# A change to a kernel

A Trainium2 kernel in raw Bass. Each change is traced through the code before it is run; then its result is given, and at the end why.

## The inputs

From the reference program:

~~~python
kernel_name = 'mk_decoder_postln_d1_seqx_r8_77d78c'
~~~

The reference program's inputs, by name, type and shape:

~~~text
x: float32 [64, 128, 128]
ctx_1024: float32 [64, 77, 128]
L0_attn_W_in: float32 [128, 512]
L0_attn_conv_w: float32 [256, 4]
L0_attn_conv_b: float32 [256]
L0_attn_W_x: float32 [256, 96]
L0_attn_W_dt: float32 [64, 256]
L0_attn_b_dt: float32 [256]
L0_attn_A_log: float32 [256, 16]
L0_attn_D: float32 [256]
L0_attn_W_out: float32 [256, 128]
L0_xattn_Wq: float32 [128, 128]
L0_xattn_Wk: float32 [128, 128]
L0_xattn_Wv: float32 [128, 128]
L0_xattn_gru_wih: float32 [384, 128]
L0_xattn_gru_whh: float32 [384, 128]
L0_xattn_gru_bih: float32 [384]
L0_xattn_gru_bhh: float32 [384]
L0_xattn_slot_norm_w: float32 [128]
L0_xattn_input_norm_w: float32 [128]
L0_ffn_Wr: float32 [128, 8]
L0_ffn_br: float32 [8]
L0_ffn_W1: float32 [8, 128, 512]
L0_ffn_W2: float32 [8, 512, 128]
~~~

## The kernel

This version passes the check below. Parts that the changes do not touch are left out, as marked.

~~~python
from contextlib import ExitStack
import concourse.bass as bass
from concourse import mybir
ALU = mybir.AluOpType
ACT = mybir.ActivationFunctionType
F32 = mybir.dt.float32
BF16 = mybir.dt.bfloat16
I32 = mybir.dt.int32
AX_X = mybir.AxisListType.X
P = 128
GB = 4
T = GB * P
HUGE = 1.0e30
LN_EPS = 1e-5
RMS_EPS = 1e-6
ROWS = 256
XROW = P + 2
# ... lines 18 to 21 left out
def need(eng, sem, value):
    if isinstance(value, int) and value <= 0:
        return
    eng.wait_ge(sem, value)
def hold(eng, sem, value, passed):
    eng.wait_ge(sem, value)
    eng.sem_inc(passed, 1)
def places(nc, stage):
    def sb(name, shape, dt=F32):
        return stage.enter_context(nc.sbuf_tensor(name, shape, dt))
    def psum(name, shape, dt=F32):
        return stage.enter_context(nc.psum_tensor(name, shape, dt))
    def sem(name):
        return stage.enter_context(nc.semaphore(name))
    return sb, psum, sem
def build_program(nc, t, out):
    x, ctx_in = t["x"], t["ctx_1024"]
    B, L, D = x.shape
# ... lines 40 to 43 left out
    NG = B // GB
    NT = B * L
    assert L == P and D == P and C == 2 and R + 2 * NS == 96 and T == 512 and NG % 2 == 0
    NE = t["L0_ffn_Wr"].shape[1]
    xs = nc.dram_tensor("sorted_x", [NE * NT + SPARE, XROW], F32).ap()
    with ExitStack() as stack:
        ident = stack.enter_context(nc.sbuf_tensor("ident", [P, P], F32))
        base = stack.enter_context(nc.sbuf_tensor("base", [P, NE], F32))
        base_start = stack.enter_context(nc.sbuf_tensor("base_start", [P, NE], F32))
        e_index = stack.enter_context(nc.sbuf_tensor("e_index", [P, NE], F32))
# ... lines 54 to 62 stand in the diff
            x1T = first_two.enter_context(nc.sbuf_tensor("x1T", [P, NT], F32))
            whhT = first_two.enter_context(nc.sbuf_tensor("whhT", [P, 3 * P], F32))
            kq_rows = nc.dram_tensor("kq_rows", [NG, P, GB * M], F32).ap()
            vw_rows = nc.dram_tensor("vw_rows", [NG, GB * M, 3 * P], F32).ap()
            kq_stored = first_two.enter_context(nc.semaphore("kq_stored"))
            vw_stored = first_two.enter_context(nc.semaphore("vw_stored"))
            made = whhT, kq_rows, vw_rows, kq_stored, vw_stored
            with ExitStack() as stage:
                mamba_stage(nc, t, *places(nc, stage), x1T, ident, made, NG, NS, C, R)
            with ExitStack() as stage:
                slot_stage(nc, t, *places(nc, stage), x1T, ident, made, xs, pieces, base, base_start, e_index, NG)
        with ExitStack() as stage:
            expert_stage(nc, t, *places(nc, stage), ident, xs, pieces, base, base_start, e_index, out)
def mamba_stage(nc, t, sb, psum, sem, x1T, ident, made, NG, NS, C, R):
# ... lines 77 to 81 left out
    RING = 4
# ... lines 83 to 166 left out
    u_full = sem("unit_full")
    u_read = sem("unit_read")
# ... lines 169 to 175 left out
    BANK = {"P": 0, "K": 1, "V0": 0, "V1": 0, "V2": 0, "xT": 1, "z0": 1, "xb0": 0, "xb1": 1, "z1": 0, "dbl": 1, "dt0": 0, "dt1": 1, "out": 0, "var": 1}
    ACT_PRE = ["xT", "xb0", "xb1", "dbl", "relu0", "abs0", "relu1", "abs1", "exp", "ln"]
    ACT_TAIL = ["cent", "sq", "lnv", "rstd"]
# ... lines 179 to 208 left out
    def _(sp):
# ... lines 210 to 230 left out
        def load_ctx(g):
            need(sp, u_full, unit("P", g - 1))
            sp.dma_start(ctx[:], t["ctx_1024"][g * GB:(g + 1) * GB].rearrange("b m d -> m b d")).then_inc(ctx_loaded, 16)
        def store_kq(g):
            sp.wait_ge(u_read, unit("K", g))
            sp.dma_start(kq_rows[g], kq_out[:]).then_inc(kq_stored, 16)
        def store_vw(g):
            sp.wait_ge(u_read, unit("V1", g))
            sp.dma_start(vw_rows[g, 0:2 * P].rearrange("(k p) f -> p k f", p=P), vw_out[:, 0:2]).then_inc(vw_stored, 16)
        def store_vw_rest(g):
            sp.wait_ge(u_read, unit("V2", g))
# ... lines 242 to 287 left out
    def _(pool):
        pool.memset(ident[:], 0.0).then_inc(consts_pool, 1)
        pool.memset(all_one[:], 1.0).then_inc(consts_pool, 1)
        pool.memset(eps_col[:], LN_EPS).then_inc(consts_pool, 1)
# ... lines 292 to 294 left out
        def prepare(g, par, name):
            if name == "dt":
                pool.wait_ge(act_pre, apre("ln", g))
                pool.tensor_tensor(dt[:, par], relu[:], softp[:], ALU.add).then_inc(pool_pre, 1)
            if name == "dtx":
                need(pool, pool_pre, ppre("dt", g))
                pool.wait_ge(act_pre, apre("xb1", g))
                pool.tensor_tensor(dtx[:, par], dt[:, par], xb[:], ALU.mult).then_inc(pool_pre, 1)
            if name == "first":
                pool.wait_ge(pool_pre, ppre("dtx", g))
                pool.sem_inc(pool_done, 1)
                pool.memset(dt[:, par].rearrange("p c (b l) -> p (c b) l", l=P)[:, :, 0:1], HUGE).then_inc(pool_pre, 1)
        def feed(g, par, n):
# ... lines 308 to 312 left out
            pool.tensor_tensor(inp[:, n % RING], dtx[:, par], over_c(b_rows[:, slot, n % 2]), ALU.mult).then_inc(pool_fed, 1)
# ... lines 314 to 316 left out
        def group(g, par, first, last):
            for n in range(NS):
# ... lines 319 to 327 left out
                pool.tensor_tensor(hc[:, n % RING], state[:, n % RING], over_c(c_rows[:, slot, n % 2]), ALU.mult).then_inc(hc_ready, 1)
# ... lines 329 to 337 left out
    def _(act):
# ... lines 339 to 346 left out
        def prepare(g, par, name):
            c = int(name[-1]) if name[-1] in "01" else 0
            if name == "xT":
                act.wait_ge(misc_full, misc("xT", g))
                act.copy(x_slot(g), ps_misc[BANK["xT"]][:]).then_inc(act_pre, 1)
# ... lines 352 to 360 left out
            if name == "dbl":
                act.wait_ge(misc_full, misc("dbl", g))
                need(act, bc_stored, 16 * g)
                act.copy(xdbl[:], ps_misc[BANK["dbl"]][0:XW]).then_inc(act_pre, 1)
# ... lines 365 to 383 left out
        def centred(g):
            act.wait_ge(tail_full, after(2, 0, g))
            need(act, x1_ready, g)
            act.copy(cent[:], ps_misc[BANK["out"]][:]).then_inc(act_tail, 1)
# ... lines 388 to 394 left out
        def read_unit(g, name):
            act.wait_ge(u_full, unit(name, g))
            bank = ps_misc[BANK[name]]
            if name == "P":
                act.copy(ctxT[:], bank[:, 0:GB * M]).then_inc(u_read, 1)
            elif name == "K":
                need(act, kq_stored, 16 * g)
                act.activation(kq_out[:], bank[:, 0:GB * M], ACT.Copy, scale=w_slot[:, 0:1]).then_inc(u_read, 1)
            else:
                k = int(name[1])
                need(act, vw_stored, 32 * g)
                act.copy(vw_out[0:UNIT_ROWS[k], k], bank[0:UNIT_ROWS[k], 0:3 * P]).then_inc(u_read, 1)
# ... lines 407 to 412 left out
        def copy_b(g, n):
# ... lines 414 to 416 left out
            act.copy(ps_b[:], b_rows[:, slot, n % 2]).then_inc(b_copied, 1)
# ... lines 418 to 424 left out
        act.copy(wihT, ps_y[:, 0, 0:3 * P]).then_inc(s_copied, 1)
        act.wait_ge(s_made, 2)
        act.copy(whhT[:], ps_y[:, 1, 0:3 * P]).then_inc(s_copied, 1)
# ... lines 428 to 469 left out
    def _(dve):
        dve.wait_ge(w_loaded, 16 * NW)
        dve.wait_ge(consts_pool, 4)
        for k in range(KW):
            dve.tensor_tensor(w_conv[:, k], w_in[:, 0:C * P], conv_row[:, :, k], ALU.mult).then_inc(w_scaled, 1)
        dve.tensor_scalar_add(centre[:], ident[:], -1.0 / P).then_inc(w_scaled, 1)
        for c in range(C):
            dve.tensor_scalar(d_diag[:, c], ident[:], d_col[:, c:c + 1], None, ALU.mult).then_inc(w_scaled, 1)
        dve.wait_ge(w_scaled, KW + 3)
        dve.tensor_reduce(w_mean[:], w_out[:], AX_X, ALU.add).then_inc(w_scaled, 1)
# ... lines 480 to 482 left out
        for c in range(C):
            dve.tensor_scalar(w_out[:, c], w_out[:, c], w_mean[:, c:c + 1], None, ALU.subtract).then_inc(w_scaled, 1)
        def gated(g):
# ... lines 486 to 488 left out
            dve.tensor_tensor(yz[:], ps_y[:], sz[:], ALU.mult).then_inc(yz_ready, 1)
        def normed(g):
            dve.wait_ge(act_tail, atail("rstd", g))
            dve.tensor_tensor(x_slot(g), cent[:], ps_misc[BANK["var"]][:], ALU.mult).then_inc(x1_ready, 1)
        def feed(g, par, n):
# ... lines 494 to 497 left out
            dve.tensor_tensor(inp[:, n % RING], dtx[:, par], over_c(ps_b[:]), ALU.mult).then_inc(dve_fed, 1)
        def scan(g, par, n, c):
# ... lines 500 to 507 left out
            dve.tensor_tensor_scan(state[:, n % RING, c], ps_da[u % DA_RING][:], inp[:, n % RING, c], 0.0, ALU.mult, ALU.add).then_inc(state_ready, 1)
# ... lines 509 to 525 left out
    def _(pe):
        pe.wait_ge(consts_pool, 4)
        def fill_misc(g, par, name):
            bank = ps_misc[BANK[name]]
# ... lines 530 to 550 left out
            if name in ("dt0", "dt1"):
                c = int(name[2])
                pe.wait_ge(act_pre, apre("dbl", g))
                if c == 0:
                    need(pe, u_read, unit("P", g - 1))
                ins = pe.matmul(bank[:], w_dt[:, c * P:(c + 1) * P], xdbl[0:R], start=True, stop=True)
            ins.then_inc(misc_full, 1)
        def fill_z(g, c, last):
# ... lines 559 to 562 left out
            else:
                pe.wait_ge(u_read, unit("K", g))
            pe.matmul(ps_misc[BANK[f"z{c}"]][:], w_in[:, (C + c) * P:(C + c + 1) * P], x_slot(g), start=True, stop=True).then_inc(z_full, 1)
        def project(g, last):
# ... lines 567 to 569 left out
            elif g == NG - 1:
                pe.wait_ge(u_read, unit("V2", g))
            else:
                pe.wait_ge(u_read, unit("P", g + 1))
            bank = ps_misc[BANK["out"]]
            for c in range(C):
                pe.matmul(bank[:], w_out[:, c], yz[:, c], start=c == 0, stop=False)
            pe.matmul(bank[:], centre[:], x_slot(g), start=False, stop=True).then_inc(tail_full, 1)
# ... lines 578 to 584 left out
        def fill_unit(g, name, last):
            bank = ps_misc[BANK[name]]
            if name == "P":
                pe.wait_ge(ctx_loaded, 16 * g + 16)
                if last:
                    pe.wait_ge(u_read, unit("V2", g - 1))
                else:
                    pe.wait_ge(act_pre, apre("xb0", g + 1))
                for b in range(GB):
                    ins = pe.transpose(bank[:, b * M:(b + 1) * M], ctx[:, b], ident[0:M, 0:M])
            elif name == "K":
                pe.wait_ge(u_read, unit("P", g))
# ... lines 597 to 600 left out
                ins = pe.matmul(bank[:, 0:GB * M], kq_w[:], ctxT[:], start=True, stop=True)
            else:
# ... lines 603 to 605 left out
                else:
                    pe.wait_ge(u_read, unit(f"V{k - 1}", g))
                ins = pe.matmul(bank[0:UNIT_ROWS[k], 0:3 * P], ctxT[:, k * P:k * P + UNIT_ROWS[k]], vw_w[:], start=True, stop=True)
            ins.then_inc(u_full, 1)
# ... lines 610 to 658 left out
ITERS = 3
def slot_stage(nc, t, sb, psum, sem, x1T, ident, made, xs, pieces, base, base_start, e_index, NG):
    M = t["ctx_1024"].shape[1]
    NQ = NG // 2
    SCALE = float(P) ** -0.5
    RING = 8
    row, dest_f, dest, scattered, last_dest, last_rows = pieces
    whhT, kq_rows, vw_rows, kq_stored, vw_stored = made
    NE = t["L0_ffn_Wr"].shape[1]
    CAP = (xs.shape[0] - SPARE) // NE
    PER = CAP // (NQ * P)
    assert PER * NQ * P == CAP and SPARE == 2 * PER * P
    xs_pages = xs[0:NE * CAP].rearrange("(e q p r) d -> q p e (r d)", e=NE, q=NQ, p=P)
    xs_spare = xs[NE * CAP:].rearrange("(h p r) d -> p h (r d)", h=2, p=P)
    FOUR = 4
    units = [(q * FOUR + k, j) for q in range(NG // FOUR) for j in range(ITERS) for k in range(FOUR)]
    place_of = {unit: n for n, unit in enumerate(units)}
    N = len(units)
    ROUND = FOUR * ITERS
    ready = {}
    for g in range(NG):
# ... lines 680 to 685 stand in the diff
    ctx_r = sb("ctx_r", [M, RING, GB])
    kq = sb("kq", [P, RING, GB * M])
    vw = sb("vw", [M, RING, GB, 3 * P])
    bih = sb("bih", [P, 3])
    bhh = sb("bhh", [P, 3])
    bias = sb("bias", [P, 3])
    ones = sb("ones", [P, P])
    mean_one = sb("mean_one", [P, 1])
    m_half = sb("m_half", [P, GB])
# ... lines 695 to 716 left out
    res2 = [sb(f"res2_{k}", [P, T]) for k in range(2)]
    pad_rows = sb("pad_rows", [P, PER, XROW])
    w_r = sb("w_r", [P, NE])
    w_rows = sb("w_rows", [P, P + NE])
    b_r = sb("b_r", [P, NE])
    not_after = sb("not_after", [P, P])
    carry = sb("carry", [P, NE, GB])
    ids = sb("ids", [P, 2, GB])
    tok = [sb(f"tok{k}", [P, GB, P + NE]) for k in range(2)]
    lg = [sb(f"lg{k}", [P, GB, NE]) for k in range(2)]
    route = [sb(f"route{k}", [P, GB, NE]) for k in range(2)]
    top = [sb(f"top{k}", [P, GB]) for k in range(2)]
# ... lines 729 to 731 left out
    upto = [sb(f"upto{k}", [P, NE, GB]) for k in range(2)]
    place = [sb(f"place{k}", [P, NE, GB]) for k in range(2)]
    stats2 = [sb(f"stats2_{k}", [P, GB, 6]) for k in range(2)]
    mv2 = [sb(f"mv2_{k}", [P, GB, 2]) for k in range(2)]
    rstd2 = [sb(f"rstd2_{k}", [P, GB]) for k in range(2)]
    ps_s = psum("ps_s", [P, T])
    ps_rs = psum("ps_rs", [P, T])
    ps_d = psum("ps_d", [P, T])
    ps_r = psum("ps_r", [P, T])
    ps_z = psum("ps_z", [P, T])
    ps_hn = psum("ps_hn", [P, T])
# ... lines 743 to 751 stand in the diff
    INVERSE = ["rse", "rser"]
    STATE = ["keep", "mix", "h"]
    w_in_place = sem("slot_w_loaded")
    const2 = sem("const2")
# ... lines 756 to 766 left out
    u_full = sem("u_full")
    counted = sem("counted")
# ... lines 769 to 772 left out
    r_read = sem("r_read")
    z_read = sem("z_read")
    new_read = sem("new_read")
    u_read = sem("u_read")
    routed = sem("routed")
    meaned = sem("meaned")
    maxima_made = sem("maxima_made")
# ... lines 780 to 784 left out
    state_made = sem("state_made")
    moments_made = sem("moments_made")
    choice_made = sem("choice_made")
    ranks_made = sem("ranks_made")
# ... lines 789 to 795 stand in the diff
    dest_cast = sem("dest_cast")
    padded = sem("padded")
    spare_padded = sem("spare_padded")
    ctx_loaded = [sem(f"ctx_loaded{k}") for k in range(2)]
# ... lines 800 to 803 left out
    passed2 = [sem(f"passed2_{k}") for k in range(2)]
    def ev(names, name, n):
        return after(len(names), names.index(name), n)
    def live(n):
        return 0 <= n < N
    def post(n, late):
        return ready.get(n - late)
    def h_in(n):
        g, j = units[n]
        return x1T[:, g * T:(g + 1) * T] if j == 0 else h[g % RING][:]
    def wait_h(eng, n):
        g, j = units[n]
        if j > 0:
            eng.wait_ge(state_made, ev(STATE, "h", place_of[g, j - 1]))
# ... lines 818 to 832 stand in the diff
    blk = block.__enter__()
    @blk.sync
    def _(sp):
        sp.wait_ge(kq_stored, 16 * NG)
        sp.wait_ge(vw_stored, 32 * NG)
        def load_ctx(g):
            need(sp, ctx_sumsq[g % 2], g // 2 * GB)
            sp.dma_start(ctx[:, g % 2], t["ctx_1024"][g * GB:(g + 1) * GB].rearrange("b m d -> m b d")).then_inc(ctx_loaded[g % 2], 16)
        def load_kq(g):
            sp.dma_start(kq[:, g % RING], kq_rows[g]).then_inc(kq_loaded[g % RING], 16)
        def load_vw(g):
            sp.dma_start(vw[:, g % RING], vw_rows[g].rearrange("(b m) f -> m b f", m=M)).then_inc(vw_loaded[g % RING], 16)
        load_kq(0)
        load_ctx(0)
        for dst, src in [
            (w_r[:], t["L0_ffn_Wr"]),
            (bih[:], t["L0_xattn_gru_bih"].rearrange("(j p) -> p j", p=P)),
            (bhh[:], t["L0_xattn_gru_bhh"].rearrange("(j p) -> p j", p=P)),
            (b_r[:], t["L0_ffn_br"].rearrange("(o e) -> o e", o=1).broadcast_to([P, NE])),
        ]:
            sp.dma_start(dst, src, allow_slow_non_contiguous=True).then_inc(w_in_place, 16)
# ... lines 854 to 865 stand in the diff
        sp.wait_ge(const2, 18)
# ... lines 867 to 873 stand in the diff
        sp.wait_ge(padded, 16)
        clear_page(1)
        for g in range(RING, NG):
            load_ctx(g)
            sp.wait_ge(xn_full, place_of[g - RING, ITERS - 1] + 1)
            load_kq(g)
            load_vw(g)
# ... lines 881 to 884 left out
        for q in range(NQ - 2, NQ):
# ... lines 886 to 888 left out
    def _(pool):
        pool.memset(ones[:], 1.0).then_inc(const2, 1)
        pool.memset(mean_one[:], 1.0 / P).then_inc(const2, 1)
        pool.memset(m_half[:], -0.5).then_inc(const2, 1)
        pool.memset(carry[:], 1.0).then_inc(const2, 1)
        pool.memset(pad_rows[:], 0.0).then_inc(const2, 1)
        pool.iota(e_index[:], pattern=[[1, NE]], base=0, channel_multiplier=0, allow_small_or_imprecise_dtypes=True).then_inc(const2, 1)
        pool.iota(base[:], pattern=[[CAP, NE]], base=0, channel_multiplier=0, allow_small_or_imprecise_dtypes=True).then_inc(const2, 1)
        pool.iota(base_start[:], pattern=[[CAP, NE]], base=0, channel_multiplier=0, allow_small_or_imprecise_dtypes=True).then_inc(const2, 1)
        for k in range(2):
            pool.iota(ids[:, k], pattern=[[P, GB]], base=k * T, channel_multiplier=1, allow_small_or_imprecise_dtypes=True).then_inc(const2, 1)
# ... lines 900 to 906 left out
        pool.affine_select(out=not_after[:], in_=not_after[:], compare_op=ALU.is_gt, fill=-1.0, base=0,
                           pattern=[[1, P]], channel_multiplier=-1).then_inc(const2, 1)
        pool.wait_ge(const2, 18)
        def root_ctx(g):
            k, turn = g % 2, g // 2
            hold(pool, ctx_sumsq[k], turn * GB + GB, passed2[1])
            if g >= RING:
                hold(pool, weighed, place_of[g - RING, ITERS - 1] + 1, passed2[1])
            pool.tensor_scalar_add(ctx_r[:, g % RING], ctx_ss[:, k], RMS_EPS).then_inc(ctx_root[k], 1)
            hold(pool, ctx_root[k], 2 * turn + 1, passed2[1])
            pool.tensor_tensor(ctx_r[:, g % RING], ctx_r[:, g % RING], m_half[0:M], ALU.pow).then_inc(ctx_root[k], 1)
        def root(n):
            pool.wait_ge(meaned, n + 1)
            pool.tensor_tensor(rs[n % 2][:], ms[n % 2][:], m_half[:], ALU.pow).then_inc(rooted, 1)
        def halve(n):
            wait_h(pool, n)
            need(pool, state_made, ev(STATE, "keep", n - 2))
# ... lines 924 to 930 stand in the diff
        def logits(g):
            k = g % 2
            hold(pool, moments_made, ev(MOMENTS, "mv", g), passed2[1])
            pool.tensor_scalar_add(rstd2[k][:], mv2[k][:, :, 1], LN_EPS).then_inc(logits_made, 1)
            hold(pool, logits_made, ev(LOGITS, "veps", g), passed2[1])
            need(pool, routed, g - 1)
            pool.tensor_tensor(rstd2[k][:], rstd2[k][:], m_half[:], ALU.pow).then_inc(logits_made, 1)
            hold(pool, logits_made, ev(LOGITS, "rstd", g), passed2[1])
# ... lines 939 to 944 stand in the diff
            for b in range(GB):
                ins = pool.tensor_scalar(row[k][:, b, 0:P], tok[k][:, b, 0:P], mv2[k][:, b, 0:1], rstd2[k][:, b:b + 1], ALU.subtract, ALU.mult)
            ins.then_inc(rows_done, 1)
        def labels(g):
            k = g % 2
            hold(pool, choice_made, ev(CHOICE, "top", g), passed2[1])
            pool.tensor_scalar(row[k][:, :, P], top[k][:], 0.5, 0.5, ALU.mult, ALU.add).then_inc(labels_made, 1)
            pool.tensor_copy(row[k][:, :, P + 1], ids[:, k]).then_inc(labels_made, 1)
# ... lines 953 to 969 stand in the diff
            if live(n):
# ... lines 971 to 994 stand in the diff
    @blk.scalar
    def _(act):
        def sum_ctx(g, batches):
            k, turn = g % 2, g // 2
            act.wait_ge(ctx_loaded[k], 16 * turn + 16)
            need(act, ctx_root[k], 2 * turn)
            for b in batches:
                act.activation(ctx_sq[:, k, b], ctx[:, k, b], ACT.Square, scale=SCALE, accum_out=ctx_ss[:, k, b:b + 1]).then_inc(ctx_sumsq[k], 1)
# ... lines 1003 to 1006 left out
        def copy_scores(n):
            act.wait_ge(scores_full, n + 1)
            act.copy(sc[n % 2][:], ps_s[0:M]).then_inc(scored, 1)
        def exps(n):
            g, j = units[n]
            p = n % 2
            act.wait_ge(maxima_made, ev(MAXIMA, "nmx", n))
# ... lines 1014 to 1020 left out
        def gate_r(n):
            act.wait_ge(r_full, n + 1)
            act.activation(tr[:], ps_r[:], ACT.Tanh, bias=bias[:, 0:1], scale=0.5).then_inc(r_read, 1)
        def gate_z(n):
            act.wait_ge(z_full, n + 1)
            need(act, state_made, ev(STATE, "mix", n - 1))
            act.activation(tz[:], ps_z[:], ACT.Tanh, bias=bias[:, 1:2], scale=0.5).then_inc(z_read, 1)
        def gate_new(n):
# ... lines 1029 to 1044 stand in the diff
            if live(n - 3):
                gate_new(n - 3)
            if live(n):
                copy_scores(n)
# ... lines 1049 to 1065 stand in the diff
            for g, batches in ctx_parts(n):
                sum_ctx(g, batches)
    @blk.vector
    def _(dve):
# ... lines 1070 to 1072 left out
        def maxima(n):
            g, j = units[n]
# ... lines 1075 to 1077 left out
            dve.tensor_tensor(sc[p][:], sc[p][:], ps_rs[0:M], ALU.mult).then_inc(maxima_made, 1)
            hold(dve, maxima_made, ev(MAXIMA, "s", n), passed2[0])
            dve.reduce_max(mx[p][:], sc[p][:].rearrange("m (b s) -> m b s", b=GB), AX_X).then_inc(maxima_made, 1)
            dve.wait_ge(maxima_made, ev(MAXIMA, "mx", n))
            if j == 0:
                hold(dve, ctx_root[g % 2], 2 * (g // 2) + 2, passed2[0])
            dve.scalar_tensor_tensor(nmx[p][:], mx[p][:], -1.0, ctx_r[:, g % RING], ALU.mult, ALU.mult).then_inc(maxima_made, 1)
        def normaliser(n):
            g, j = units[n]
# ... lines 1087 to 1089 left out
            dve.wait_ge(inverse_made, ev(INVERSE, "rse", n))
            dve.tensor_tensor(rser[p][:], rse[p][0:M], ctx_r[:, g % RING], ALU.mult).then_inc(inverse_made, 1)
# ... lines 1092 to 1094 left out
        def weights(n):
            p = n % 2
            dve.wait_ge(share_full, n + 1)
            dve.wait_ge(inverse_made, ev(INVERSE, "rser", n))
            for b in range(GB):
                s = slice(b * P, (b + 1) * P)
                ins = dve.scalar_tensor_tensor(at[p][:, s], ex[p][0:M, s], rser[p][:, b:b + 1], ps_d[0:M, s], ALU.mult, ALU.mult)
            ins.then_inc(weighed, 1)
        def reset(n):
            dve.wait_ge(hn_read, n + 1)
            dve.wait_ge(r_read, n + 1)
            dve.scalar_tensor_tensor(rh[:], tr[:], 1.0, hnb[:], ALU.add, ALU.mult).then_inc(reset_done, 1)
        def new_in(n):
            dve.wait_ge(reset_done, n + 1)
            dve.wait_ge(xn_full, n + 1)
            dve.tensor_tensor(pre[:], rh[:], ps_xn[:], ALU.add).then_inc(pre_done, 1)
        def kept(n):
            dve.wait_ge(z_read, n + 1)
            dve.wait_ge(halved, n + 1)
            dve.scalar_tensor_tensor(keep[:], tz[:], 1.0, half[n % 2][:], ALU.add, ALU.mult).then_inc(state_made, 1)
        def mixed(n):
            dve.wait_ge(new_read, n + 1)
            dve.scalar_tensor_tensor(mix[:], tz[:], 1.0, nn[:], ALU.subtract, ALU.mult).then_inc(state_made, 1)
        def new_h(n):
            g, j = units[n]
            dve.wait_ge(state_made, ev(STATE, "mix", n))
# ... lines 1121 to 1130 stand in the diff
            for b in range(GB):
                ins = dve.bn_stats(stats2[k][:, b], tok[k][:, b, 0:P])
            ins.then_inc(moments_made, 1)
            hold(dve, moments_made, ev(MOMENTS, "stats", g), passed2[0])
            for b in range(GB):
                ins = dve.bn_aggr(mv2[k][:, b], stats2[k][:, b])
            ins.then_inc(moments_made, 1)
        def over_e(ap):
# ... lines 1139 to 1151 stand in the diff
            need(dve, labels_made, ev(LABELS, "gate", g - 2))
            dve.reduce_max(top[k][:], route[k][:], AX_X).then_inc(choice_made, 1)
            hold(dve, choice_made, ev(CHOICE, "top", g), passed2[0])
            dve.tensor_tensor(cand[k][:], route[k][:], over_e(top[k][:]), ALU.is_lt).then_inc(choice_made, 1)
            hold(dve, choice_made, ev(CHOICE, "less", g), passed2[0])
            dve.scalar_tensor_tensor(cand[k][:], cand[k][:], float(NE), over_b(e_index[:]), ALU.mult, ALU.add).then_inc(choice_made, 1)
            hold(dve, choice_made, ev(CHOICE, "cand", g), passed2[0])
            dve.tensor_reduce(which[k][:], cand[k][:], AX_X, ALU.min).then_inc(choice_made, 1)
        def chosen_expert(g):
            k = g % 2
            hold(dve, choice_made, ev(CHOICE, "which", g), passed2[0])
            dve.tensor_tensor(hot[k][:].rearrange("p e b -> p b e"), over_b(e_index[:]), over_e(which[k][:]), ALU.is_equal).then_inc(choice_made, 1)
            flat = "p e b -> p (e b)"
            hold(dve, choice_made, ev(CHOICE, "hot", g), passed2[0])
# ... lines 1166 to 1183 stand in the diff
        dve.wait_ge(w_in_place, 16 * 4)
        dve.tensor_tensor(bias[:, 0:2], bih[:, 0:2], bhh[:, 0:2], ALU.add).then_inc(prep_v, 1)
        dve.wait_ge(prep_v, 1)
        dve.tensor_scalar_mul(bias[:, 0:2], bias[:, 0:2], 0.5).then_inc(prep_v, 1)
        dve.tensor_scalar_mul(bias[:, 2:3], bhh[:, 2:3], 0.5).then_inc(prep_v, 1)
        dve.tensor_copy(w_rows[:, 0:P], ident[:]).then_inc(prep_v, 1)
        dve.wait_ge(prep_pe, 1)
        dve.scalar_tensor_tensor(w_rows[:, P:], ps_u[:, 0:NE], -1.0 / P, w_r[:], ALU.mult, ALU.add).then_inc(prep_v, 1)
        dve.wait_ge(const2, 18)
        for n in range(LAST):
# ... lines 1194 to 1207 stand in the diff
                denominators(n - 1)
            if live(n - 2):
# ... lines 1210 to 1225 stand in the diff
                new_in(n - 2)
    @blk.tensor
# ... lines 1228 to 1255 stand in the diff
            need(pe, weighed, n - 1)
            for b in range(GB):
                ins = pe.matmul(ps_d[:, b:b + 1], columns(sq[n % 2], b), mean_one[:], start=True, stop=True)
            ins.then_inc(ssq_full, 1)
        def scores(n):
            g, j = units[n]
            need(pe, scored, n)
            if j == 0:
                pe.wait_ge(kq_loaded[g % RING], 16 * (g // RING) + 16)
            for b in range(GB):
                ins = pe.matmul(ps_s[0:M, b * P:(b + 1) * P], kq[:, g % RING, b * M:(b + 1) * M], columns(h_in(n), b), start=True, stop=True)
            ins.then_inc(scores_full, 1)
# ... lines 1268 to 1273 stand in the diff
        def den(n):
            p = n % 2
            pe.wait_ge(inverse_made, ev(INVERSE, "rse", n))
            pe.wait_ge(meaned, min(n + 2, N))
# ... lines 1278 to 1280 left out
        def den_spread(n):
            pe.wait_ge(shared, n + 1)
            for b in range(GB):
                ins = pe.transpose(ps_d[0:M, b * P:(b + 1) * P], rdn[n % 2][:, b:b + 1].broadcast_to([P, M]), ident[:])
            ins.then_inc(share_full, 1)
# ... lines 1286 to 1288 left out
        def gate_h(n, k, bank, read):
            need(pe, read, n)
            pe.matmul(bank[:], whhT[:, k * P:(k + 1) * P], h_in(n), start=True, stop=False, skip_group_check=True)
        def gate_x(n, k, bank, full, adds):
            g, j = units[n]
# ... lines 1294 to 1296 left out
            for b in range(GB):
                ins = pe.matmul(bank[:, b * P:(b + 1) * P], vw[:, g % RING, b, k * P:(k + 1) * P], at[n % 2][:, b * P:(b + 1) * P],
# ... lines 1299 to 1305 left out
        pe.matmul(ps_u[:, 0:NE], ones[:], w_r[:], start=True, stop=True).then_inc(prep_pe, 1)
        for n in range(LAST):
            if live(n - 2):
                gate_hn(n - 2)
                gate_h(n - 2, 0, ps_r, r_read)
                gate_x(n - 2, 0, ps_r, r_full, True)
            if live(n):
                root_spread(n)
            if live(n - 1):
# ... lines 1315 to 1333 stand in the diff
            if live(n + 1):
                ssq(n + 1)
                scores(n + 1)
    block.__exit__(None, None, None)
def expert_stage(nc, t, sb, psum, sem, ident, xs, pieces, base, base_start, e_index, out):
    NE = t["L0_ffn_Wr"].shape[1]
    FF = t["L0_ffn_W1"].shape[2]
    FC = FF // P
    B = out.shape[0]
    NQ = B // (2 * GB)
    NT = B * P
    NJ = (NT + NE * (ROWS - 1)) // ROWS
    HALVES = ROWS // P
# ... lines 1347 to 1352 stand in the diff
    xrow = sb("xrow", [P, NBUF, HALVES, XROW])
    xcol = sb("xcol", [P, 2, ROWS])
    act_h = sb("act_h", [P, 2, FC, ROWS])
    total = sb("total", [P, NBUF, HALVES, P])
    target = sb("target", [P, NBUF, HALVES], I32)
# ... lines 1358 to 1367 left out
    count_i = sb("count_i", [P, NE], I32)
# ... lines 1369 to 1375 left out
    expert = sb("expert", [P, NJ], I32)
    first_row = sb("first_row", [P, NJ], I32)
# ... lines 1378 to 1419 left out
    def _(sp):
# ... lines 1421 to 1435 left out
        for lane in range(2):
            sp.wait_ge(scattered[lane], 16 * GB * NQ)
        over_tiles(sp, tile, 0)
    @blk.gpsimd
    def _(pool):
        pool.memset(m_half3[:], -0.5).then_inc(const3, 1)
        pool.memset(all_ones[:], 1.0).then_inc(const3, 1)
        pool.iota(j_index[:], pattern=[[1, NJ]], base=0, channel_multiplier=0, allow_small_or_imprecise_dtypes=True).then_inc(const3, 1)
        for lane in range(2):
            pool.wait_ge(last_dest[lane], 1)
            pool.tensor_copy(dest[lane][:], dest_f[lane][:]).then_inc(last_dest[lane], 1)
            hold(pool, last_dest[lane], 2, passed3)
            hold(pool, last_rows[lane], 3, passed3)
            for b in range(GB):
                pool.indirect_dma_start(xs, bass.IndirectOffsetOnAxis(ap=dest[lane][:, b:b + 1], axis=0), row[lane][:, b, :], None).then_inc(scattered[lane], 16)
        pool.wait_ge(const3, 3)
        def root(j, buf, pair):
            pool.wait_ge(veps_done, pair + 1)
            w = width(j)
            pool.tensor_tensor(rstd3[:, buf:buf + w], veps3[:, buf:buf + w], m_half3[:, 0:w], ALU.pow).then_inc(rooted3, 1)
        def store(j, buf):
            hold(pool, row_done, j + 1, passed3)
# ... lines 1458 to 1490 left out
    def _(dve):
# ... lines 1492 to 1500 left out
        def over_e(ap):
            return ap.rearrange("p (j o) -> p j o", o=1).broadcast_to([P, NJ, NE])
# ... lines 1503 to 1523 left out
        def shift(j, buf, pair):
            dve.wait_ge(rooted3, pair + 1)
            w = width(j)
            dve.scalar_tensor_tensor(shift3[:, buf:buf + w], mv3[:, buf:buf + w, :, 0], -1.0, rstd3[:, buf:buf + w], ALU.mult, ALU.mult).then_inc(shifted, 1)
# ... lines 1528 to 1543 left out
        def variances(j, buf, pair):
            w = width(j)
            hold(dve, aggr_done, j + w, passed3)
            dve.tensor_scalar_add(veps3[:, buf:buf + w], mv3[:, buf:buf + w, :, 1], LN_EPS).then_inc(veps_done, 1)
# ... lines 1548 to 1615 left out
~~~

## The check

Each version is built for the chip and then run in the instruction-level simulator with its race detector on. The run must end, and the outputs must be finite and agree with the reference within bounds. A version can fail by a data race, a semaphore race, a deadlock, NaN or inf, wrong values, a read of memory that it has not written, or a refusal by the build. The simulator fills memory that was never written with NaN and refuses most reads of bytes that still belong to an earlier tile. The race detector takes semaphore waits and drains, with what follows from them, as order. Queue order serves between TensorE's matmuls and transposes, except in the row-tile case below; on another engine it does not order a compute instruction's write after an earlier compute instruction's read, whatever the distance. It also counts as data races, when nothing orders them, two engines on one PSUM bank and 32-partition quadrant, reads included; two matmuls from different row tiles of one tiling mode into one bank and quadrant; and two Pool instructions in which different Q7 cores both read or both write the same 16 partitions, the cores being counted from each operand's start partition. A wait on an engine's compute instruction covers its earlier compute instructions. Most reads of SBUF or PSUM bytes last written under another tensor's name are refused, padding included.

## Change 1, to the kernel above

~~~diff
--- before.py
+++ after.py
@@ -54,9 +54,9 @@
         scattered = [stack.enter_context(nc.semaphore(f"scattered{k}")) for k in range(2)]
         last_dest = [stack.enter_context(nc.semaphore(f"last_dest{k}")) for k in range(2)]
         last_rows = [stack.enter_context(nc.semaphore(f"last_rows{k}")) for k in range(2)]
-        row = [stack.enter_context(nc.sbuf_tensor(f"row{k}", [P, GB, XROW], F32)) for k in range(2)]
-        dest_f = [stack.enter_context(nc.sbuf_tensor(f"dest_f{k}", [P, GB], F32)) for k in range(2)]
-        dest = [stack.enter_context(nc.sbuf_tensor(f"dest{k}", [P, GB], I32)) for k in range(2)]
+        row = [stack.enter_context(nc.sbuf_tensor(f"row{k}", [P, GB, XROW], F32)) for k in range(4)]
+        dest_f = [stack.enter_context(nc.sbuf_tensor(f"dest_f{k}", [P, GB], F32)) for k in range(4)]
+        dest = [stack.enter_context(nc.sbuf_tensor(f"dest{k}", [P, GB], I32)) for k in range(4)]
         pieces = row, dest_f, dest, scattered, last_dest, last_rows
         with ExitStack() as first_two:
             M = ctx_in.shape[1]
@@ -680,6 +680,9 @@
         spread = 2 * (g % FOUR) if g < NG - FOUR else 0
         ready[place_of[g, ITERS - 1] + 3 + spread] = g
     LAST = N + 9
+    END = NG - FOUR
+    def kept_row(g):
+        return g % 2 if g < NG - 2 else 2 + g % 2
     ctx = sb("ctx", [M, 2, GB, P])
     ctx_sq = sb("ctx_sq", [M, 2, GB, P])
     ctx_ss = sb("ctx_ss", [M, 2, GB])
@@ -743,9 +746,12 @@
     ps_xn = psum("ps_xn", [P, T])
     ps_u = psum("ps_u", [P, T])
     COUNT_AT = 2 * (P + NE)
+    def count_bank(g):
+        return ps_u[:, COUNT_AT:] if g < END else ps_r
     MOMENTS = ["stats", "mv"]
     CHOICE = ["top", "less", "cand", "which", "hot", "upto"]
     RANKS = ["based", "base", "chosen", "dest_f"]
+    END_LOGITS = ["veps", "scaled", "logits"]
     LOGITS = ["veps", "rstd", "scaled", "logits"]
     LABELS = ["gate", "id", "next_id"]
     MAXIMA = ["s", "mx", "nmx"]
@@ -789,7 +795,10 @@
     rooted = sem("rooted")
     halved = sem("halved")
     summed = sem("slot_summed")
-    last_summed = sem("last_summed")
+    end_summed = sem("end_summed")
+    end_logits = sem("end_logits")
+    end_rooted = sem("end_rooted")
+    end_rows = sem("end_rows")
     logits_made = sem("logits_made")
     rows_done = sem("rows_done")
     labels_made = sem("labels_made")
@@ -818,15 +827,15 @@
     def columns(ap, b):
         return ap[:, b * P:(b + 1) * P]
     def root_at(g):
-        return g - 1 if g < FOUR else (g // FOUR - 1) * ROUND + ITERS * (g % FOUR) + 1
+        return g if g < FOUR else (g // FOUR - 1) * ROUND + ITERS * (g % FOUR) + 4
     def ctx_parts(n):
-        for g in range(2, NG):
-            if n == max(0, root_at(g) - 2):
+        for g in range(1, NG):
+            if n == root_at(g) - (1 if g < FOUR else 2):
                 yield g, range(0, 2)
-            if n == max(0, root_at(g) - 1):
+            if n == root_at(g) - 1:
                 yield g, range(2, GB)
     def ctx_roots(n):
-        for g in range(2, NG):
+        for g in range(1, NG):
             if n == root_at(g):
                 yield g
     block = nc.Block()
@@ -854,12 +863,14 @@
         load_kq(1)
         load_ctx(1)
         load_vw(0)
-        for g in range(2, FOUR):
-            load_kq(g)
-            load_vw(g - 1)
+        load_kq(2)
+        load_kq(3)
+        load_vw(1)
         load_ctx(2)
+        load_vw(2)
         load_ctx(3)
-        load_vw(FOUR - 1)
+        load_vw(3)
+        load_ctx(4)
         pad = pad_rows[:].rearrange("p r d -> p (r d)").rearrange("p (o x) -> p o x", o=1)
         def clear_page(q):
             sp.dma_start(xs_pages[bass.ds(q, 1)].rearrange("q p e x -> p (q e) x"), pad.broadcast_to([P, NE, PER * XROW])).then_inc(padded, 16)
@@ -867,7 +878,8 @@
         sp.dma_start(xs_spare, pad.broadcast_to([P, 2, PER * XROW])).then_inc(spare_padded, 16)
         clear_page(0)
         for g in range(FOUR, RING):
-            load_ctx(g)
+            if g > FOUR:
+                load_ctx(g)
             load_kq(g)
             load_vw(g)
         sp.wait_ge(spare_padded, 16)
@@ -924,7 +936,7 @@
             pool.tensor_scalar(half[n % 2][:], h_in(n), 0.5, None, ALU.mult).then_inc(halved, 1)
         def residual(g):
             hold(pool, state_made, ev(STATE, "h", place_of[g, ITERS - 1]), passed2[1])
-            need(pool, u_full, 2 * (g - 2) + 2)
+            need(pool, u_full, g - 1)
             pool.tensor_tensor(res2[g % 2][:], h[g % RING][:], x1T[:, g * T:(g + 1) * T], ALU.add).then_inc(summed, 1)
         def over_e(ap):
             return ap.rearrange("p (b o) -> p b o", o=1).broadcast_to([P, GB, NE])
@@ -939,6 +951,10 @@
             pool.tensor_tensor(lg[k][:], tok[k][:, :, P:], over_e(rstd2[k][:]), ALU.mult).then_inc(logits_made, 1)
             hold(pool, logits_made, ev(LOGITS, "scaled", g), passed2[1])
             pool.tensor_tensor(lg[k][:], lg[k][:], b_r[:].rearrange("p (o e) -> p o e", o=1).broadcast_to([P, GB, NE]), ALU.add).then_inc(logits_made, 1)
+        def end_root(g):
+            k = g % 2
+            pool.wait_ge(end_logits, ev(END_LOGITS, "veps", g - END))
+            pool.tensor_tensor(rstd2[k][:], rstd2[k][:], m_half[:], ALU.pow).then_inc(end_rooted, 1)
         def normed(g):
             k = g % 2
             hold(pool, scattered[k], 16 * GB * (g // 2), passed2[1])
@@ -953,17 +969,18 @@
             hold(pool, labels_made, ev(LABELS, "id", g), passed2[1])
             pool.tensor_scalar_add(ids[:, k], ids[:, k], float(2 * T)).then_inc(labels_made, 1)
         def last_labels(g):
-            k = g % 2
+            k, r = g % 2, kept_row(g)
             hold(pool, choice_made, ev(CHOICE, "top", g), passed2[1])
-            hold(pool, scattered[k], 16 * GB * (NQ - 1), passed2[1])
-            pool.tensor_scalar(row[k][:, :, P], top[k][:], 0.5, 0.5, ALU.mult, ALU.add).then_inc(last_rows[k], 1)
-            pool.tensor_copy(row[k][:, :, P + 1], ids[:, k]).then_inc(last_rows[k], 1)
+            pool.tensor_scalar(row[r][:, :, P], top[k][:], 0.5, 0.5, ALU.mult, ALU.add).then_inc(last_rows[k], 1)
+            pool.tensor_copy(row[r][:, :, P + 1], ids[:, k]).then_inc(last_rows[k], 1)
         def scatter(g):
             k = g % 2
             hold(pool, ranks_made, ev(RANKS, "dest_f", g), passed2[1])
             pool.tensor_copy(dest[k][:], dest_f[k][:]).then_inc(dest_cast, 1)
             hold(pool, padded, (g // 2) * 16 + 16, passed2[1])
             hold(pool, dest_cast, g + 1, passed2[1])
+            if g >= END:
+                hold(pool, end_rows, g - END + 1, passed2[1])
             for b in range(GB):
                 pool.indirect_dma_start(xs, bass.IndirectOffsetOnAxis(ap=dest[k][:, b:b + 1], axis=0), row[k][:, b, :], None).then_inc(scattered[k], 16)
         for n in range(LAST):
@@ -971,24 +988,26 @@
                 root(n)
             if n == 0:
                 root_ctx(0)
-                root_ctx(1)
             if live(n - 2):
                 halve(n - 2)
             g = post(n, 0)
-            if g is not None and g < NG - 1:
+            if g is not None and g < END:
                 residual(g)
+            g = post(n, 5)
+            if g is not None and g >= END:
+                labels(g) if g < NG - 2 else last_labels(g)
             g = post(n, 6)
             if g is not None and g < NG - 2:
                 scatter(g)
             g = post(n, 4)
-            if g is not None and g < NG - 2:
+            if g is not None and g < END:
                 normed(g)
             g = post(n, 2)
             if g is not None:
-                logits(g)
+                logits(g) if g < END else end_root(g)
             g = post(n, 5)
-            if g is not None:
-                labels(g) if g < NG - 2 else last_labels(g)
+            if g is not None and g < END:
+                labels(g)
             for g in ctx_roots(n):
                 root_ctx(g)
         pool.wait_ge(padded, NQ * 16)
@@ -1029,16 +1048,20 @@
             act.wait_ge(pre_done, n + 1)
             act.activation(nn[:], pre[:], ACT.Tanh, bias=bih[:, 2:3]).then_inc(new_read, 1)
         def read_u(g, part):
-            act.wait_ge(u_full, 2 * g + part + 1)
-            need(act, rows_done, g - 1)
-            act.copy(tok[g % 2][:, 2 * part:2 * part + 2].rearrange("p b d -> p (b d)"), ps_u[:, 0:2 * (P + NE)]).then_inc(u_read, 1)
+            act.wait_ge(u_full, g + 1)
+            need(act, rows_done, min(g - 1, END))
+            need(act, end_rows, g - 1 - END)
+            bank = ps_u if part == 0 else ps_rs
+            act.copy(tok[g % 2][:, 2 * part:2 * part + 2].rearrange("p b d -> p (b d)"), bank[:, 0:2 * (P + NE)]).then_inc(u_read, 1)
         def route_tanh(g):
-            act.wait_ge(logits_made, ev(LOGITS, "logits", g))
+            if g < END:
+                act.wait_ge(logits_made, ev(LOGITS, "logits", g))
+            else:
+                act.wait_ge(end_logits, ev(END_LOGITS, "logits", g - END))
             need(act, choice_made, ev(CHOICE, "less", g - 2))
             act.activation(route[g % 2][:], lg[g % 2][:], ACT.Tanh, scale=0.5).then_inc(routed, 1)
         square(0)
         sum_ctx(0, range(GB))
-        sum_ctx(1, range(GB))
         act.wait_ge(prep_v, 5)
         act.wait_ge(const2, 18)
         for n in range(LAST):
@@ -1049,17 +1072,16 @@
             if live(n - 2):
                 gate_hn(n - 2)
                 gate_r(n - 2)
-            g = post(n, 1)
-            if g is not None:
-                read_u(g, 0)
             if live(n + 1):
                 square(n + 1)
             if live(n):
                 exps(n)
+            g = post(n, 1)
+            if g is not None:
+                read_u(g, 0)
+                read_u(g, 1)
             if live(n - 2):
                 gate_z(n - 2)
-            if g is not None:
-                read_u(g, 1)
             g = post(n, 3)
             if g is not None:
                 route_tanh(g)
@@ -1121,10 +1143,10 @@
             if j == 0:
                 need(dve, summed, g - RING + 1)
             dve.scalar_tensor_tensor(h[g % RING][:], mix[:], -0.5, keep[:], ALU.mult, ALU.add).then_inc(state_made, 1)
-        def last_residual(g):
-            dve.wait_ge(u_full, 2 * (g - 2) + 2)
+        def end_residual(g):
+            dve.wait_ge(u_full, g - 1)
             dve.wait_ge(state_made, ev(STATE, "h", place_of[g, ITERS - 1]))
-            dve.tensor_tensor(res2[g % 2][:], h[g % RING][:], x1T[:, g * T:(g + 1) * T], ALU.add).then_inc(last_summed, 1)
+            dve.tensor_tensor(res2[g % 2][:], h[g % RING][:], x1T[:, g * T:(g + 1) * T], ALU.add).then_inc(end_summed, 1)
         def statistics(g):
             k = g % 2
             dve.wait_ge(u_read, 2 * g + 2)
@@ -1139,13 +1161,27 @@
             return ap.rearrange("p (b o) -> p b o", o=1).broadcast_to([P, GB, NE])
         def over_b(ap):
             return ap.rearrange("p (o e) -> p o e", o=1).broadcast_to([P, GB, NE])
-        def last_norm(g):
+        def end_veps(g):
             k = g % 2
-            dve.wait_ge(logits_made, ev(LOGITS, "rstd", g))
-            dve.wait_ge(scattered[k], 16 * GB * (NQ - 1))
+            hold(dve, moments_made, ev(MOMENTS, "mv", g), passed2[0])
+            dve.tensor_scalar_add(rstd2[k][:], mv2[k][:, :, 1], LN_EPS).then_inc(end_logits, 1)
+        def end_scaled(g):
+            k = g % 2
+            dve.wait_ge(end_rooted, g - END + 1)
+            need(dve, routed, g - 1)
+            dve.tensor_tensor(lg[k][:], tok[k][:, :, P:], over_e(rstd2[k][:]), ALU.mult).then_inc(end_logits, 1)
+            hold(dve, end_logits, ev(END_LOGITS, "scaled", g - END), passed2[0])
+            dve.tensor_tensor(lg[k][:], lg[k][:], over_b(b_r[:]), ALU.add).then_inc(end_logits, 1)
+        def end_norm(g):
+            k, r = g % 2, kept_row(g)
+            if g < NG - 2:
+                dve.wait_ge(scattered[k], 16 * GB * (g // 2))
             for b in range(GB):
-                ins = dve.tensor_scalar(row[k][:, b, 0:P], tok[k][:, b, 0:P], mv2[k][:, b, 0:1], rstd2[k][:, b:b + 1], ALU.subtract, ALU.mult)
-            ins.then_inc(last_rows[k], 1)
+                ins = dve.tensor_scalar(row[r][:, b, 0:P], tok[k][:, b, 0:P], mv2[k][:, b, 0:1], rstd2[k][:, b:b + 1], ALU.subtract, ALU.mult)
+            ins.then_inc(end_rows, 1)
+            if g >= NG - 2:
+                dve.wait_ge(end_rows, g - END + 1)
+                dve.sem_inc(last_rows[k], 1)
         def highest(g):
             k = g % 2
             dve.wait_ge(routed, g + 1)
@@ -1166,18 +1202,20 @@
             dve.tensor_tensor_scan(upto[k][:].rearrange(flat), carry[:].rearrange(flat), hot[k][:].rearrange(flat), 0.0, ALU.mult, ALU.add).then_inc(choice_made, 1)
         def ranks(g):
             k, n = g % 2, NE * GB
-            ranked = ps_u[:, COUNT_AT:COUNT_AT + n].rearrange("p (e b) -> p e b", b=GB)
+            counts = count_bank(g)
+            ranked = counts[:, 0:n].rearrange("p (e b) -> p e b", b=GB)
             dve.wait_ge(counted, g + 1)
-            need(dve, dest_cast, g - 1)
             dve.tensor_tensor(place[k][:], ranked, base[:].rearrange("p (e o) -> p e o", o=1).broadcast_to([P, NE, GB]), ALU.add).then_inc(ranks_made, 1)
             hold(dve, ranks_made, ev(RANKS, "based", g), passed2[0])
-            dve.tensor_tensor(base[:], base[:], ps_u[:, COUNT_AT + n:COUNT_AT + n + NE], ALU.add).then_inc(ranks_made, 1)
+            dve.tensor_tensor(base[:], base[:], counts[:, n:n + NE], ALU.add).then_inc(ranks_made, 1)
         def destinations(g):
             k = g % 2
             hold(dve, ranks_made, ev(RANKS, "base", g), passed2[0])
             dve.tensor_tensor(place[k][:], place[k][:], hot[k][:], ALU.mult).then_inc(ranks_made, 1)
             hold(dve, ranks_made, ev(RANKS, "chosen", g), passed2[0])
-            dve.tensor_reduce(dest_f[k][:], place[k][:].rearrange("p e b -> p b e"), AX_X, ALU.add).then_inc(ranks_made, 1)
+            if g < NG - 2:
+                need(dve, dest_cast, g - 1)
+            dve.tensor_reduce(dest_f[kept_row(g)][:], place[k][:].rearrange("p e b -> p b e"), AX_X, ALU.add).then_inc(ranks_made, 1)
             if g >= NG - 2:
                 dve.wait_ge(ranks_made, ev(RANKS, "dest_f", g))
                 dve.sem_inc(last_dest[k], 1)
@@ -1194,14 +1232,17 @@
             if live(n):
                 mean_sq(n)
             g = post(n, 2)
-            if g is not None:
+            if g is not None and n < N:
                 statistics(g)
+                if g >= END:
+                    end_veps(g)
             if live(n - 3):
                 kept(n - 3)
                 mixed(n - 3)
                 new_h(n - 3)
-                if units[n - 3] == (NG - 1, ITERS - 1):
-                    last_residual(NG - 1)
+            g = post(n, 0)
+            if g is not None and g >= END:
+                end_residual(g)
             if live(n):
                 maxima(n)
             if live(n - 1):
@@ -1210,16 +1251,22 @@
                 reset(n - 2)
             if live(n - 1):
                 weights(n - 1)
+            g = post(n, 5)
+            if g is not None:
+                ranks(g)
+                destinations(g)
             g = post(n, 4)
             if g is not None:
                 highest(g)
                 chosen_expert(g)
-                if g >= NG - 2:
-                    last_norm(g)
-            g = post(n, 5)
-            if g is not None:
-                ranks(g)
-                destinations(g)
+            g = post(n, 3)
+            if g is not None and g >= END:
+                end_scaled(g)
+                end_norm(g)
+            g = post(n, 2)
+            if g is not None and n >= N:
+                statistics(g)
+                end_veps(g)
             if live(n):
                 normaliser(n)
             if live(n - 2):
@@ -1228,28 +1275,34 @@
     def _(pe):
         made_u = [0]
         made_counts = [0]
-        def make_u(g, part):
+        def make_u(g, n):
             k = g % 2
-            need(pe, u_read, made_u[0])
-            need(pe, ranks_made, ev(RANKS, "base", made_counts[0] - 1))
-            if g < NG - 1:
+            need(pe, u_read, 2 * made_u[0])
+            need(pe, ranks_made, ev(RANKS, "base", min(made_counts[0], END) - 1))
+            pe.wait_ge(maxima_made, ev(MAXIMA, "s", min(n, N - 1)))
+            if g < END:
                 pe.wait_ge(summed, g + 1)
             else:
-                pe.wait_ge(last_summed, 1)
-            for b in range(2 * part, 2 * part + 2):
+                pe.wait_ge(end_summed, g - END + 1)
+            for b in range(GB):
                 at_col = (b % 2) * (P + NE)
-                ins = pe.matmul(ps_u[:, at_col:at_col + P + NE], res2[k][:, b * P:(b + 1) * P], w_rows[:], start=True, stop=True)
+                bank = ps_u if b < 2 else ps_rs
+                ins = pe.matmul(bank[:, at_col:at_col + P + NE], res2[k][:, b * P:(b + 1) * P], w_rows[:], start=True, stop=True)
             ins.then_inc(u_full, 1)
             made_u[0] += 1
         def count(g):
             k, n = g % 2, NE * GB
-            need(pe, u_read, made_u[0])
-            need(pe, ranks_made, ev(RANKS, "base", made_counts[0] - 1))
+            counts = count_bank(g)
+            if g < END:
+                need(pe, u_read, 2 * made_u[0])
+            else:
+                need(pe, r_read, N)
+                need(pe, ranks_made, ev(RANKS, "base", g - 1))
             pe.wait_ge(choice_made, ev(CHOICE, "upto", g))
-            ranked = ps_u[:, COUNT_AT:COUNT_AT + n]
+            ranked = counts[:, 0:n]
             pe.matmul(ranked, not_after[:], hot[k][:].rearrange("p e b -> p (e b)"), start=True, stop=False, skip_group_check=True)
             pe.matmul(ranked, ones[:], upto[k][:].rearrange("p e b -> p (e b)"), start=False, stop=True, skip_group_check=True)
-            pe.matmul(ps_u[:, COUNT_AT + n:COUNT_AT + n + NE], ones[:], upto[k][:, :, GB - 1], start=True, stop=True).then_inc(counted, 1)
+            pe.matmul(counts[:, n:n + NE], ones[:], upto[k][:, :, GB - 1], start=True, stop=True).then_inc(counted, 1)
             made_counts[0] += 1
         def ssq(n):
             pe.wait_ge(squared, n + 1)
@@ -1268,6 +1321,7 @@
         def root_spread(n):
             pe.wait_ge(rooted, n + 1)
             need(pe, maxima_made, ev(MAXIMA, "s", n - 1))
+            need(pe, u_read, 2 * made_u[0])
             for b in range(GB):
                 ins = pe.transpose(ps_rs[0:M, b * P:(b + 1) * P], rs[n % 2][:, b:b + 1].broadcast_to([P, M]), ident[:])
             ins.then_inc(spread_full, 1)
@@ -1315,19 +1369,17 @@
                 den(n - 1)
             if live(n - 2):
                 gate_h(n - 2, 1, ps_z, z_read)
+            if live(n - 1):
+                den_spread(n - 1)
             g = post(n, 1)
             if g is not None:
                 if g == 0:
                     pe.wait_ge(prep_v, 5)
-                make_u(g, 0)
-            if live(n - 1):
-                den_spread(n - 1)
+                make_u(g, n)
             if live(n - 2):
                 gate_x(n - 2, 1, ps_z, z_full, True)
                 need(pe, pre_done, n - 2)
                 gate_x(n - 2, 2, ps_xn, xn_full, False)
-            if g is not None:
-                make_u(g, 1)
             g = post(n, 4)
             if g is not None:
                 count(g)
@@ -1347,6 +1399,7 @@
     NBUF = 6
     PEEL = 9
     row, dest_f, dest, scattered, last_dest, last_rows = pieces
+    row, dest_f, dest = row[2:], dest_f[2:], dest[2:]
     assert NBUF % 2 == 0 and (NJ - PEEL) % NBUF == 0 and PEEL % 2 == 1 and PEEL >= NBUF and FC == 4
     w1 = sb("w1", [P, NBUF, FF])
     w2 = sb("w2", [P, NBUF, FC, P])
~~~

### Trace

1. Hunks in order.
 - `row`, `dest_f`, `dest` grow from 2 to 4 buffers.
 - `END = NG - FOUR` and `kept_row` are added, and `count_bank` picks `ps_u` or `ps_r`.
 - `END_LOGITS`, `end_summed`, `end_logits`, `end_rooted`, `end_rows` are new.
 - `root_at`, `ctx_parts`, `ctx_roots` and the SP load order shift.
 - Pool: `u_full` thresholds, `end_root`, `last_labels` on `kept_row`, an `end_rows` hold in `scatter`, a reordered loop.
 - ACT: `read_u` takes part 1 from `ps_rs` and moves after `exps`; `route_tanh` branches.
 - DVE: `end_residual`, `end_veps`, `end_scaled`, `end_norm`; the `dest_cast` need moves; the loop is reordered.
 - PE: one `make_u` over `ps_u` and `ps_rs`, end counts in `ps_r`, a `u_read` need in `root_spread`.
 - Expert stage: slices `[2:]`.

2. Timetable. place_of[g,2] = 12q+8+k, so ordinary groups are ready at 12q+11+3k, which is every 3 trips; END-1 is ready at N-4. The last four are ready at N-1, N, N+1, N+2. The latest action is `ranks` of NG-1 at N+7, below LAST = N+9.

3. `ps_rs` has two uses. Can `make_u` overwrite the roots before DVE reads them? It waits `ev(MAXIMA, "s", min(n, N - 1))`, the only printed read of the roots in that bank. The next `root_spread` has `need(pe, u_read, 2 * made_u[0])`, so ACT's two copies are over first. `u_full` is now one per group and `u_read` two; the users `g + 1`, `g - 1`, `2 * g + 2` and `2 * made_u[0]` agree.

 Is there a cycle? On DVE, `maxima(n)` precedes `denominators(n-1)`, and on PE `make_u` follows `den_spread(n-1)`; DVE reaches "s" without `make_u` of trip n. ACT reads after `exps(n)`, which needs only those maxima. The order advances.

4. `ps_u` bank between ACT, DVE and PE. `make_u` waits `base` of the last count placed in `ps_u`: at N+1, made_counts = END, so it waits for `ranks(END-1)`. DVE runs that in N+1 after `reset(N-1)`, whose PE inputs are issued before `make_u`. `count(END-1)`, at N after `make_u(END)`, waits for both of its reads. No overlap and no cycle.

5. `ps_r` for end counts. `count(END)` at N+3 waits `need(pe, r_read, N)`, every gate read, and `base` of g-1 before each write. DVE reads only after `counted`. `count(END+1)` at N+4 needs `ranks(END)`, which DVE now runs before `highest(END+1)` in that trip, so the hunk's swap is what keeps it moving.

6. The moved `need(dve, dest_cast, g - 1)`: does `place[k]` lose its order against the reduction of g-2? `ranks(g)` writes `place[k]`, and queue order alone would not serve. But `destinations(g-1)` held DVE on `base` of g-1, 4(g-1)+2, above `dest_f` of g-2 at 4(g-1). That closes it. `dest_f` itself still gets the need just before its write, and the last two go to fresh buffers.

7. End chain by trips.
 - N+1: `statistics(END)` and `end_veps` (count 1), then Pool `end_root`.
 - N+2: `end_scaled(END)` (counts 2, 3) and `end_norm(END)`, then `end_veps(END+1)` (4).

 With post 3 placed before post 2, the increments match three per group. ACT `route_tanh(END)` at N+2 waits for 3, and `highest(END)` at N+3 follows. `read_u(END+2)` at N+2 waits `end_rows` 1 from that trip; `read_u(END+3)` at N+3 waits 2, from `end_norm(END+1)`, whose `scattered` comes from Pool's scatter of END-1 at N+2. `statistics(END+2)` at N+3 needs only ACT's N+2. No loop forms.

8. Overwrites in that chain. `end_veps` writes `rstd2[k]` that `normed(g-2)` or `end_norm(g-2)` read: `read_u(g)` waited `rows_done` of min(g-1, END), or `end_rows` of g-1-END, and DVE waited that `u_read`. For END+1 the value END covers `normed(END-1)`; for END+2, `end_rows` 1 covers `end_norm(END)`. `mv2` and `tok` ride on the same waits. `lg[k]` is protected by `need(dve, routed, g - 1)`.

9. Pool no longer runs `normed` for END and END+1, which held `scattered`. Can `labels(END)` overwrite `row[k]` while the old scatter reads it? `labels` holds `choice_made` top(END) at N+3, after DVE's own wait on `scattered[k]` in `end_norm(END)` at N+2. `dest[k]` in `scatter(END)` is ordered likewise through `ranks_made`. Row data is held by `hold(pool, end_rows, g - END + 1, passed2[1])`, and labels by the `dest_cast` hold, which covers earlier Pool work.

10. `last_labels` lost its `scattered` hold. It writes `row[2]`, `row[3]`, which nothing else reads in this stage. Is `ids[:, k]` settled? `labels(END)` at N+4 precedes `scatter(END)` at N+5, whose `dest_cast` hold covers `next_id`; `last_labels(END+2)` is at N+6. For the other lane it is N+5, N+6, N+7. `last_rows` still reaches 3: two from Pool, one from DVE after its `end_rows` wait. The expert stage uses `row[2:]`, `dest_f[2:]`, `dest[2:]`; all 130 columns and `dest_f` are written there under those names, and it writes `dest` itself.

11. `res2`: the residual for g waits `u_full` g-1, that is `make_u(g-2)`. END+2 at N+1 needs `make_u(END)` at N; END+3 at N+2 needs that of N+1. `new_h` needs `summed` of at most NG-8, below END, so the smaller `summed` total suffices.

12. Context start. `root_at` gives 1, 2, 3 and then 4, 7, 10, 13 and 16. `sum_ctx(1)` ends trip 0 and `root_ctx(1)` ends Pool trip 1, when `maxima(1)` waits for it; Pool's earlier wait in that trip is `meaned` 2, issued before that maximum. `load_ctx(2)`, `load_ctx(3)` and `load_ctx(4)` wait for sums of trips 0, 0 and 1. `kq` 2 and 3 and `vw` 1 are queued ahead of those waits, and `vw` 2 and 3 wait on nothing later than trip 0. `sum_ctx(4)` in ACT trip 2 needs `root_ctx(2)`, Pool trip 2, fed by ACT trip 1. `load_ctx(8)` needs group 6, summed in trips 8 and 9, and is used at 14. The new order holds.

13. Legality and size. Pool touches no PSUM in the new code. Each DVE instruction has at most one PSUM input, including `ranks` on `ps_r`. Matmul outputs of 2(P+NE) columns take the same width in `ps_rs` as in `ps_u`. SBUF grows by two rows of 2080 bytes plus 64, about 4.1 KiB; the total cannot be formed, since many allocations are left out. Three semaphores are added net, also against an unseen total.

14. Weighing. No printed line gives an unordered access, a cycle or a missing write. The riskiest new access is the PE write of `ps_rs` inside the softmax pipeline, closed by the maxima wait before it and the `u_read` need in `root_spread`. What remains is space and unseen lines. The forecast is a pass.

Verdict before the run: it passes the check (chance of passing: 85 in 100).

### Result

The version passed the check.

## Why change 1 passed

A near version failed with a data race:

~~~text
PsumBankConflict: PSUM bank conflict (core 0): DVE READ(ps_u) and the earlier PE WRITE(ps_u) both use PSUM bank 7, partitions 0-31, and nothing orders them: the earlier instruction is PE instruction #2795 and engine DVE is only synchronized with PE instructions through #2792.
Prior Instruction I-16256 :  PE Matmult out=[dt.float32@ps_u_set+136:[[512, 128], [1, 136]]] in=[dt.float32@w_rows_set:[[136, 128], [1, 136]], dt.float32@res2_1_set+128:[[512, 128], [1, 128]]] start_tensor_calc=True stop_tensor_calc=True tile_size=(128, 128) tile_position=(0, 0) 
[cut]
~~~

From that version to this one:

~~~diff
--- before.py
+++ after.py
@@ -1275,8 +1275,9 @@
     def _(pe):
         made_u = [0]
+        made_counts = [0]
         def make_u(g, n):
             k = g % 2
             need(pe, u_read, 2 * made_u[0])
-            need(pe, ranks_made, ev(RANKS, "base", min(g, END) - 2))
+            need(pe, ranks_made, ev(RANKS, "base", min(made_counts[0], END) - 1))
             pe.wait_ge(maxima_made, ev(MAXIMA, "s", min(n, N - 1)))
             if g < END:
@@ -1303,4 +1304,5 @@
             pe.matmul(ranked, ones[:], upto[k][:].rearrange("p e b -> p (e b)"), start=False, stop=True, skip_group_check=True)
             pe.matmul(counts[:, n:n + NE], ones[:], upto[k][:, :, GB - 1], start=True, stop=True).then_inc(counted, 1)
+            made_counts[0] += 1
         def ssq(n):
             pe.wait_ge(squared, n + 1)
~~~

The easy place to break is `ps_u` where the timetable turns dense. Ordinary groups are three trips apart, so `count(g-1)` follows `make_u(g)` in the same trip, and the last count before `make_u(g)` is that of g-2. The final groups are one trip apart. `make_u(END)` and then `count(END-1)` stand in trip N; `make_u(END+1)` in N+1 follows that count, whose result `ranks(END-1)` still reads from `ps_u`.

The passing wait, `min(made_counts[0], END) - 1`, gives END-1 there, so `base` of `ranks(END-1)` covers both bank reads. The near version's `min(g, END) - 2` gives END-2 and leaves them out.

The message fits: the PE write to `ps_u` at column 136 from `res2_1` is the b = 1 matmul of an odd group, END+1. The DVE read is not named; likely it is `ranks(END-1)`. Sync only through #2792 likely comes from `reset`, through `r_read`, two instructions before the pair of `make_u` writes. The deciding rule is the check's: two engines on one bank and quadrant need order; the Trainium skill's PSUM page also calls this a hardware error.

DVE can reach that `ranks`: `reset(N-1)` ahead of it needs only matmuls issued before `make_u`.

The trace in hindsight. The forecast was right, and step 4 decided it: "at N+1, made_counts = END", so the wait is for `ranks(END-1)`. Step 14 ranked `ps_rs` as riskiest, while the near run broke on `ps_u`.

Step 12 is false where it says "wait for sums of trips 0, 0 and 1": `sum_ctx(0, range(GB))` stands before the loop, so the three are before the loop, trip 0 and trip 1. The order it concluded is unaffected.

Step 5 is false where it says "the hunk's swap is what keeps it moving". With `highest(END+1)` and `chosen_expert(END+1)` first, `ranks(END)` would still wait only for `count(END)` of trip N+3, so DVE would reach it without `count(END+1)`, and there would be no cycle.

Step 3 rests partly on left-out lines of `exps`; step 13 left the SBUF and semaphore totals open. The pass settles both for the checker: the version built and ran. The chip itself was not run.

To carry over. When a change packs the last groups of a pipeline closer together, recount which reader last used each shared PSUM bank at every transition. A wait derived from a fixed group distance can then miss a read that a count of what was actually issued covers.
